# A change to a kernel

A Trainium2 kernel in raw Bass for eight cores. Each change is traced through the code before it is run; then its result is given, and at the end why.

## The inputs

From the reference program:

~~~python
kernel_name = 'mk_seq_preln_d1_jaxref_2048_1e8b78'
def setup_inputs(seed: int = 0):
    np.random.seed(seed)
    _w = jnp.asarray
    def _L0_attn_setup():
        import jax, jax.numpy as jnp
        import numpy as np
        B, S, D, H, DK, DL, DR = (2, 2048, 2048, 16, 128, 512, 64)
        EPS = 1e-06
        def _rmsnorm(x, w):
            return x * jax.lax.rsqrt(jnp.mean(x * x, axis=-1, keepdims=True) + EPS) * w
        def _rope_tables(seq_len, d):
            quarter = d // 4
            freq = (1.0 / 10000.0) ** jnp.linspace(0.0, 1.0, quarter, dtype=jnp.float32)
            freq = jnp.concatenate([freq, jnp.zeros((quarter,), jnp.float32)])
            theta = jnp.arange(seq_len, dtype=jnp.float32)[:, None] * freq[None, :]
            return (jnp.cos(theta), jnp.sin(theta))
        def _apply_rope(x, cos, sin):
            half = x.shape[-1] // 2
            x1, x2 = (x[..., :half], x[..., half:])
            c = cos[None, None, :, :]
            s = sin[None, None, :, :]
            y1 = x1 * c + x2 * s
            y2 = -x1 * s + x2 * c
            return jnp.concatenate([y1, y2], axis=-1)
        key = jax.random.key(seed)
        ks = jax.random.split(key, 9)
        w = lambda k, sh: jax.random.normal(k, sh, jnp.float32) * 0.02
        return {'x': jax.random.normal(ks[0], (B, S, D), jnp.float32), 'wq': w(ks[1], (D, H * DK)), 'w_kv_down': w(ks[2], (D, DL)), 'w_k_rope': w(ks[3], (DL, H * DR)), 'w_k_nope': w(ks[4], (DL, H * (DK - DR))), 'wv': w(ks[5], (DL, H * DK)), 'wo': w(ks[6], (H * DK, D)), 'q_norm_w': jnp.ones((DK,), jnp.float32), 'k_norm_w': jnp.ones((DK,), jnp.float32)}
    _L0_attn_in = _L0_attn_setup()
    def _L0_ffn_setup():
        import jax, jax.numpy as jnp
        import numpy as np
        D_MODEL = 2048
        D_FF = 8192
        BATCH = 4
        SEQ = 2048
        MAX_EXP = 4
        NUM_BITS = 8
        C_CHUNKS = 2
        SCALE = 0.1
        def _pow2_ternary(key, out_dim, in_dim, max_exp):
            k1, k2 = jax.random.split(key)
            t = jax.random.randint(k1, (out_dim, in_dim), -1, 2).astype(jnp.float32)
            e = jax.random.randint(k2, (out_dim, in_dim), 0, max_exp + 1).astype(jnp.float32)
            return t * jnp.exp2(-e)
        def _lookup_act(h):
            total_bits = NUM_BITS * C_CHUNKS
            qmax = 2 ** (total_bits - 1) - 1
            qmin = -2 ** (total_bits - 1)
            q = jnp.clip(jnp.round(h / SCALE), qmin, qmax)
            return jax.nn.gelu(q * SCALE)
        key = jax.random.key(seed)
        kx, k1, k2 = jax.random.split(key, 3)
        x = jax.random.normal(kx, (BATCH, SEQ, D_MODEL), dtype=jnp.float32)
        W1 = _pow2_ternary(k1, D_FF, D_MODEL, MAX_EXP)
        W2 = _pow2_ternary(k2, D_MODEL, D_FF, MAX_EXP)
        return {'x': x, 'W1': W1, 'W2': W2}
    _L0_ffn_in = _L0_ffn_setup()
    _d = {
        "L0_attn_x": _L0_attn_in["x"],
        "L0_attn_wq": _L0_attn_in["wq"],
        "L0_attn_w_kv_down": _L0_attn_in["w_kv_down"],
        "L0_attn_w_k_rope": _L0_attn_in["w_k_rope"],
        "L0_attn_w_k_nope": _L0_attn_in["w_k_nope"],
        "L0_attn_wv": _L0_attn_in["wv"],
        "L0_attn_wo": _L0_attn_in["wo"],
        "L0_attn_q_norm_w": _L0_attn_in["q_norm_w"],
        "L0_attn_k_norm_w": _L0_attn_in["k_norm_w"],
        "L0_ffn_W1": _L0_ffn_in["W1"],
        "L0_ffn_W2": _L0_ffn_in["W2"],
    }
    _x0 = _d["L0_attn_x"]
    _d["L0_attn_x"] = jax.random.normal(jax.random.fold_in(jax.random.key(seed), 1), (8, 2048, 2048), dtype=_x0.dtype)
    del _x0
    return _d
~~~

## The kernel

This version passes the check below. Parts that the changes do not touch are left out, as marked.

~~~python
import contextlib
import numpy as np
import concourse.bass as bass
import concourse.mybir as mybir
from concourse.alu_op_type import AluOpType as OP
from concourse.bass_utils import run_bass_kernel_spmd
F32 = mybir.dt.float32
BF16 = mybir.dt.bfloat16
AF = mybir.ActivationFunctionType
AX = mybir.AxisListType.X
S, D, H, DK, DL, DFF = 2048, 2048, 16, 128, 512, 8192
M32 = float(np.float32(1.5 * 2 ** 23))
M64 = float(1.5 * 2 ** 52)
PI_LO = float(np.nextafter(np.float32(np.pi), np.float32(0.0)))
INV_2PI = float(np.float32(1.0 / (2.0 * np.pi)))
C2PI_HI = 6.28125
C2PI_LO = float(2.0 * np.pi - 6.28125)
EXP_ROOM = 75.0
PERM = list(range(0, 16)) + list(range(32, 48)) + list(range(16, 32)) + list(range(48, 128))
FREQ = [float(f) for f in
        np.float32(1.0 / 10000.0) ** np.linspace(0.0, 1.0, 16, dtype=np.float32)]
BASE = 16512
R2 = BASE
R1 = R2 + 65536
R34 = R1 + 65792
MISC = R34 + 65536
def steps():
    out = []
    for g in range(4):
        for qb in range(4):
            for hh in range(4):
                for kt in range(4 * qb + 4):
                    out.append((g, qb, hh, kt))
    return out
STEPS = steps()
NPAIR = 320
NIT = 646
UNIT_END = [n for n, (g, qb, hh, kt) in enumerate(STEPS) if kt == 4 * qb + 3]
def unit_of(n):
    g, qb, hh, kt = STEPS[n]
    return g * 16 + qb * 4 + hh
def diag_of(n):
    g, qb, hh, kt = STEPS[n]
    return kt - 4 * qb
DIAG_UPTO = [sum(1 for q in range(p + 1) if diag_of(2 * q) >= 0) for p in range(NPAIR)]
COL0 = [256 if diag_of(2 * p) == 2 else 0 for p in range(NPAIR)]
def out_bank(h):
    return 4 + h % 3
def kb_of(i):
    if i < 6:
        return (-26, -22, -18, -14, -6, -2)[i]
    if i < 8:
        return 2 + 6 * (i - 6)
    if i < 16:
        return 16 + 8 * (i - 8)
    return 80 + 9 * (i - 16)
def k_at(i, first, second, third, fourth=None):
    if i < 6:
        return kb_of(i) + first
    if i < 8:
        return kb_of(i) + second
    return kb_of(i) + (third if i < 16 or fourth is None else fourth)
KB = {kb_of(i): i for i in range(64)}
V_AT = {k_at(i, 2, 4, 5): i for i in range(64)}
VE_AT = {k_at(i, 3, 5, 6): i for i in range(64)}
RED_AT = {k_at(i, 3, 6, 7): i for i in range(64)}
NORM_AT = {k_at(i, 6, 9, 11): i for i in range(64)}
def k_tr(i):
    return k_at(i, 8, 12, 15, 16)
IT0 = -28
QKV0 = 57
def its_of(n):
    return range(IT0 + 4 * (n - QKV0), IT0 + 4 * (n - QKV0) + 4)
TSEQ = sorted([(k_tr(i), 0, i) for i in range(64)] +
              [(UNIT_END[u] + 8, 1, u) for u in range(64)])
TIDX = {(kind, i): e for e, (it, kind, i) in enumerate(TSEQ)}
TAT = {}
for _e, (_it, _kind, _i) in enumerate(TSEQ):
    TAT.setdefault(_it, []).append((_kind, _i))
ORDER7 = sorted([(it, 0, "K", i) for it, i in KB.items()] + [(it, 1, "V", i) for it, i in V_AT.items()] +
                [(k_tr(i), 2, "T", i) for i in range(6, 64)])
LAST7 = {ORDER7[e][2:]: ORDER7[e - 1][2:] for e in range(1, len(ORDER7))}
QSEQ = [(r // 8, 8 * hf + r % 8) for hf in range(2) for r in range(16)] + \
       [(g, tc) for g in (2, 3) for tc in range(16)]
QEND = [max(n for n in range(64) if QSEQ[n][0] == g) for g in range(4)]
TILES = []
# ... lines 87 to 90 left out
TPOS = {x: m for m, x in enumerate(TILES)}
QBANK = [TPOS["q", n] % 4 for n in range(64)]
LBANK = [TPOS["l", i] % 4 for i in range(16)]
LN_TR = {m: m + 2 for m in range(6)} | {9 + 2 * k: 8 + k for k in range(8)}
LN_PREP = {m: m + 3 for m in range(5)} | {6 + 2 * k: 8 + k for k in range(8)}
LN_STAT = {m - 1: c for m, c in LN_PREP.items() if m >= 1}
NPRE, NRING = 4, 12
def w_index(tb, part, k):
    return tb * 128 + part * 64 + k
def a_pos(fc):
    if fc < 16:
        return 32 + fc
    if fc < 48:
        return fc - 16
    return fc
def build_nc():
    nc = bass.Bass("TRN2", target_bir_lowering=False)
    def din(name, shape):
        return nc.dram_tensor(name, shape, F32, kind="ExternalInput").ap()
# ... lines 110 to 121 left out
    out_h = nc.dram_tensor("out", [S, D], F32, kind="ExternalOutput").ap()
    w1b_h = nc.dram_tensor("w1b", [64, 128, 2048], BF16, kind="Internal").ap()
    w2b_h = nc.dram_tensor("w2b", [64, 128, 2048], BF16, kind="Internal").ap()
    x2_h = nc.dram_tensor("x2s", [S, D], F32, kind="Internal").ap()
    def sb(name, shape, dt, off):
        return nc.alloc_sbuf_tensor_at(name, [128] + shape, dt, offset=off).ap()
    qT = sb("qT", [16, 2048], BF16, R2)
    xa = [sb(f"xa{i}", [2048], F32, R2 + 32768 + 8192 * i) for i in range(3)]
# ... lines 130 to 140 left out
    tb_one = sb("tb_one", [4], F32, R2 + 9216)
    ln1T = sb("ln1T", [16, 16, 128], BF16, R1)
    kT = [sb("kT0", [4, 2048], BF16, R1), sb("kT1", [4, 2048], BF16, R1 + 32896)]
    vt = [sb("v0", [16, 4, 129], BF16, R1 + 16384), sb("v1", [16, 4, 129], BF16, R1 + 49280)]
    xd = [sb(f"xd{i}", [2048], F32, R1 + 8192 * i) for i in range(3)]
    lnd = [sb(f"lnd{i}", [2048], BF16, R1 + 24576 + 4096 * i) for i in range(2)]
    act = sb("act", [64, 512], BF16, R1)
    wpre = [sb(f"wpre{i}", [2048], BF16, R1 + 49152 + 4096 * i) for i in range(NPRE)]
    latT = sb("latT", [4, 2048], BF16, R34)
    wkv = sb("wkv", [16, 512], BF16, R34 + 16384)
    wk = sb("wk", [4, 2048], BF16, R34 + 16384)
    wq = [sb("wq0", [16, 512], BF16, R34 + 32768), sb("wq1", [16, 512], BF16, R34 + 49152)]
    wv = sb("wv", [4, 2048], BF16, R34 + 32768)
    wo = [sb("wo0", [16, 512], BF16, R34 + 49152)] + \
         [sb(f"wo{i}", [16, 512], BF16, R34 + 16384 * (i - 1)) for i in range(1, 4)]
    wr = [sb(f"wr{i}", [2048], BF16, R34 + 4096 * i) for i in range(NRING)]
    xr = [sb(f"xr{i}", [512], F32, R34 + 49152 + 2048 * i) for i in range(8)]
    ident = sb("ident", [128], BF16, MISC)
    tri = sb("tri", [128], BF16, MISC + 256)
    ck = sb("ck", [16, 16], F32, MISC + 512)
    sk = sb("sk", [16, 16], F32, MISC + 1536)
    Z = MISC + 2560
    cq = sb("cq", [16, 2, 16], F32, Z)
    sq = sb("sq", [16, 2, 16], F32, Z + 2048)
    pt = [sb(f"pt{i}", [1024], BF16, (Z, Z + 2048, Z + 7168)[i]) for i in range(3)]
    qn = [sb(f"qn{i}", [4, 128], BF16, Z + 4096 + 1024 * i) for i in range(2)]
    avt = [sb(f"avt{i}", [4, 128], BF16, Z + 4096 + 1024 * i) for i in range(2)]
    rt1 = sb("rt1", [4, 2, 16], F32, Z + 6144)
    rt2 = sb("rt2", [4, 2, 16], F32, Z + 6656)
    ktoka = [sb(f"ktoka{i}", [4, 128], BF16, R1 + 32896 + 1024 * i) for i in range(2)]
    ktokb = [sb(f"ktokb{i}", [4, 128], BF16, R34 + 49152 + 1024 * i) for i in range(4)]
    ktok = [ktoka[i % 2] if i < 6 else ktokb[i % 4] for i in range(64)]
    KFREE = [None if i < 2 or 6 <= i < 10 else i - 2 if i < 6 else i - 4 for i in range(64)]
    ksq = sb("ksq", [4, 128], F32, Z + 9216)
    t1 = [sb(f"t1{i}", [512], F32, Z + 2048 * i) for i in range(2)]
    t2 = [sb(f"t2{i}", [512], F32, Z + 4096 + 2048 * i) for i in range(2)]
    V0 = Z + 11264
    sqj = sb("sqj", [4, 128], BF16, V0 + 1056)
    bn = [sb(f"bn{i}", [4, 6], F32, V0 + 0 + 96 * i) for i in range(2)]
    mv = [sb(f"mv{i}", [2], F32, V0 + 192 + 32 * i) for i in range(2)]
    sd = [sb(f"sd{i}", [1], F32, V0 + 256 + 32 * i) for i in range(2)]
    rr = [sb(f"rr{i}", [1], F32, V0 + 320 + 32 * i) for i in range(2)]
    nm = [sb(f"nm{i}", [1], F32, V0 + 384 + 32 * i) for i in range(2)]
    qss = [sb(f"qss{i}", [4], F32, V0 + 448 + 32 * i) for i in range(2)]
    qsd = [sb(f"qsd{i}", [4], F32, V0 + 512 + 32 * i) for i in range(2)]
    qr = [sb(f"qr{i}", [4], F32, V0 + 576 + 32 * i) for i in range(2)]
    kss = [sb(f"kss{i}", [4], F32, V0 + 640 + 32 * i) for i in range(2)]
    krs = [sb(f"krs{i}", [4], F32, V0 + 704 + 32 * i) for i in range(2)]
    rl = sb("rl", [4], F32, V0 + 768)
    kwc = sb("kwc", [1], F32, V0 + 800)
    qwc = sb("qwc", [1], F32, V0 + 832)
    nb = sb("nb", [1], F32, V0 + 864)
    eps1 = sb("eps1", [1], F32, V0 + 896)
    eps2 = sb("eps2", [1], F32, V0 + 928)
    epsq = sb("epsq", [1], F32, V0 + 960)
    half = sb("half", [4], F32, V0 + 992)
    kms = sb("kms", [4], F32, V0 + 1024)
    qwb = sb("qwb", [128], F32, Z + 7168)
    kwb = sb("kwb", [128], F32, Z + 7680)
    qkm = sb("qkm", [2], F32, Z + 8192)
    bnd = sb("bnd", [1], F32, Z + 8224)
    def view(ap, off, dims):
        return bass.AP(ap.tensor, ap.offset + off, [[ap.ap[0][0], 128]] + dims)
    with contextlib.ExitStack() as stk:
        spair = [stk.enter_context(nc.psum_tensor(f"s{i}", [128, 1024], F32))[:, :]
                 for i in range(2)]
        bank = [spair[i // 2][:, 512 * (i % 2):512 * (i % 2) + 512] for i in range(4)] + \
               [stk.enter_context(nc.psum_tensor(f"b{i}", [128, 512], F32))[:, :]
                for i in range(4, 8)]
        bankh = [b.bitcast(BF16) for b in bank]
        def sem(name):
            return stk.enter_context(nc.semaphore(name))
        def sems(name, n):
            return [stk.enter_context(nc.semaphore(f"{name}{i}")) for i in range(n)]
# ... lines 215 to 227 left out
        d_o = sems("d_o", 8)
        s_fill = sem("s_fill")
        s_cst = sem("s_cst")
        s_ang = sem("s_ang")
# ... lines 232 to 254 left out
        s_qn = sem("s_qn")
        s_qro = sem("s_qro")
        s_qT = sem("s_qT")
        s_qE = sem("s_qE")
        s_K = sem("s_K")
        s_V = sem("s_V")
        s_kc = sem("s_kc")
        s_ksq = sem("s_ksq")
        s_kred = sem("s_kred")
        s_kms = sem("s_kms")
        s_krs = sem("s_krs")
        s_kro = sem("s_kro")
        s_vE = sem("s_vE")
        s_T = sem("s_T")
        s_TE = sem("s_TE")
        s_S = sem("s_S")
        s_exp = sem("s_exp")
        s_msk = sem("s_msk")
        s_av = sem("s_av")
        s_avE = sem("s_avE")
        s_wo = sem("s_wo")
        s_woE = sem("s_woE")
        s_w = sem("s_w")
        s_f1a = sem("s_f1a")
        s_f1b = sem("s_f1b")
        s_gel = sem("s_gel")
        s_f2 = sem("s_f2")
        s_f2E = sem("s_f2E")
        def sync_prog(sy):
# ... lines 284 to 286 left out
            for c in range(1, 16):
                if c == 1:
                    sy.wait_ge(d_xa[0], 16)
                elif c == 2:
                    sy.wait_ge(d_xa[1], 16)
                else:
                    sy.wait_ge(s_ln, c - 2)
                sy.dma_start(out=xa[c % 3], in_=x_h[c * 128:(c + 1) * 128, :]
                             ).then_inc(d_xa[c % 3], 16)
            sy.wait_ge(s_av, 480)
            for c in range(3):
                sy.dma_start(out=xd[c], in_=x_h[c * 128:(c + 1) * 128, :]).then_inc(d_xd[c], 16)
            sy.wait_ge(d_c[0], 128)
            sy.wait_ge(s_av, 640)
            for w in range(NPRE):
                sy.dma_start(out=wpre[w], in_=w1b_h[w]).then_inc(d_wp[w], 16)
# ... lines 303 to 335 left out
        def gpsimd_prog(g):
            def load_cast(out, in_, sm):
                g.dma_start(out=out, in_=in_, max_dma_last_dim=8192).then_inc(sm, 16)
            def cast_batch(b):
                if b >= 3:
                    g.wait_ge(d_c[b - 3], 128)
                src, dst, k0 = (w1_h, w1b_h, 8 * b) if b < 8 else (w2_h, w2b_h, 8 * (b - 8))
                for k in range(k0, k0 + 8):
                    g.dma_start(out=dst[k], in_=src[k]).then_inc(d_c[b], 16)
            def load_halves(out, in_, sm):
                for p in range(2):
                    load_cast(out[:, 8 * p:8 * p + 8, :], in_[:, 8 * p:8 * p + 8, :], sm)
            load_halves(wq[0], wq_h[0], d_wq[0])
            g.iota(tb_pos, pattern=[[128, 16]], base=0, channel_multiplier=1,
                   allow_small_or_imprecise_dtypes=True)
            for f in range(16):
                g.memset(tb_fr[:, f:f + 1], FREQ[f])
            g.memset(tb_one, 1.0)
            g.memset(eps1, 1e-5)
            g.memset(eps2, 1e-7)
            g.memset(epsq, 1e-6)
            g.memset(half, -0.5)
            g.memset(ident, 1.0)
            g.memset(tri, 1.0).then_inc(s_fill, 1)
            g.wait_ge(s_fill, 1)
            g.affine_select(ident, ident, pattern=[[-1, 128]], compare_op=OP.is_equal, fill=0.0,
                            base=0, channel_multiplier=1)
            g.affine_select(tri, tri, pattern=[[1, 128]], compare_op=OP.is_ge, fill=0.0,
                            base=0, channel_multiplier=-1).then_inc(s_cst, 1)
            g.wait_ge(d_sm, 64)
            g.memset(qwc[0:32, :], 1.0).then_inc(s_cst, 1)
            g.wait_ge(d_wq[0], 32)
            load_halves(wkv, wkv_h, d_kv)
            g.wait_ge(d_kv, 32)
            load_halves(wq[1], wq_h[1], d_wq[1])
            g.wait_ge(s_ln, 14)
            g.wait_ge(d_xa[0], 16 * 6)
# ... lines 373 to 388 left out
            g.wait_ge(s_Q, 57)
            g.memset(vt[0][:, :, :, 128:129], 1.0).then_inc(s_ones, 1)
            def key_part(it):
                if it - 1 in KB:
                    i = KB[it - 1]
                    g.wait_ge(s_kc, i + 1)
                    if i >= 1:
                        g.wait_ge(s_kred, i)
                    g.tensor_tensor(ksq, ktok[i], ktok[i], OP.mult).then_inc(s_ksq, 1)
                if it - 1 in RED_AT:
                    i = RED_AT[it - 1]
                    g.wait_ge(s_kred, i + 1)
                    g.tensor_scalar(kms, kss[i % 2], 128.0 * 1e-6, None, OP.add).then_inc(s_kms, 1)
                    g.wait_ge(s_kms, i + 1)
                    g.tensor_tensor(krs[i % 2], kms, half, OP.pow).then_inc(s_krs, 1)
            for it in range(IT0, 0):
                key_part(it)
            g.wait_ge(s_Q, 64)
            g.memset(vt[1][:, :, :, 128:129], 1.0).then_inc(s_ones, 1)
            for it in range(0, NIT):
                key_part(it)
                if it % 43 == 20 and 5 + it // 43 < 16:
                    cast_batch(5 + it // 43)
                if it == 522:
                    g.wait_ge(s_T, TIDX[0, 63] + 1)
                    g.wait_ge(s_V, 64)
                    for q in range(4):
                        load_cast(wo[q], wo_h[q], d_wo[q])
        def rope(v, buf, ct, st, tc):
            xv = view(buf, 0, [[128, 4], [16, 2], [1, 16]])
            v.tensor_tensor(rt1, xv, ct, OP.mult)
            v.tensor_tensor(rt2, xv, st, OP.mult)
            v.drain()
            v.tensor_tensor(buf[:, :, 0:16], rt1[:, :, 0, :], rt2[:, :, 1, :], OP.add)
            return v.tensor_tensor(buf[:, :, 16:32], rt1[:, :, 1, :], rt2[:, :, 0, :], OP.subtract)
        def vector_prog(v):
            v.wait_ge(s_cst, 1)
            v.tensor_scalar(tb_one[:, 1:2], tb_one[:, 0:1], M64, -M64, OP.add, OP.add)
            v.tensor_tensor(tb_ang, view(tb_pos, 0, [[1, 16], [0, 16]]),
                            view(tb_fr, 0, [[0, 16], [1, 16]]), OP.mult)
            v.drain()
            ang = view(tb_ang, 0, [[1, 256]])
            v.tensor_scalar(tb_one[:, 2:3], tb_one[:, 1:2], -1.0, 1.0, OP.mult, OP.add)
            v.tensor_scalar(tb_u, ang, INV_2PI, None, OP.mult)
            v.drain()
            v.tensor_scalar(tb_a, tb_u, M32, -M32, OP.add, OP.add)
            v.tensor_scalar(tb_b, tb_u, M64, -M64, OP.add, OP.add)
            v.drain()
            v.scalar_tensor_tensor(tb_k, tb_a, tb_one[:, 2:3], tb_b, OP.mult, OP.add)
            v.drain()
            v.scalar_tensor_tensor(tb_a, tb_k, -C2PI_HI, ang, OP.mult, OP.add)
            v.drain()
            v.scalar_tensor_tensor(tb_b, tb_k, -C2PI_LO, tb_a, OP.mult, OP.add)
            v.drain()
            v.tensor_scalar(tb_r, tb_b, PI_LO, -PI_LO, OP.min, OP.max).then_inc(s_ang, 1)
            def stats(c):
                v.wait_ge(d_xa[c % 3], 16 * (c // 3 + 1))
                for j in range(4):
                    v.bn_stats(bn[c % 2][:, j, :], xa[c % 3][:, 512 * j:512 * j + 512])
                v.drain()
                v.bn_aggr(mv[c % 2], bn[c % 2]).then_inc(s_st, 1)
            def factors(c):
                v.wait_ge(s_sd, c + 1)
                v.reciprocal(rr[c % 2], sd[c % 2])
                v.drain()
                v.scalar_tensor_tensor(nm[c % 2], mv[c % 2][:, 0:1], -1.0, rr[c % 2],
                                       OP.mult, OP.mult).then_inc(s_rn, 1)
            def ln_copy(c):
                v.wait_ge(s_lT, 2 * c + 1)
                v.tensor_copy(view(ln1T, c * 2048, [[1, 1024]]), bankh[6]).then_inc(s_lE, 1)
# ... lines 459 to 474 left out
            def bound_squared():
                v.tensor_tensor(qwb, qwb, qwb, OP.mult)
                v.tensor_tensor(kwb, kwb, kwb, OP.mult)
                v.drain()
                v.tensor_reduce(qkm[:, 0:1], qwb, axis=AX, op=OP.max)
                v.tensor_reduce(qkm[:, 1:2], kwb, axis=AX, op=OP.max)
                v.drain()
                v.tensor_tensor(bnd, qkm[:, 0:1], qkm[:, 1:2], OP.mult).then_inc(s_bnd, 1)
            def exp_bias():
                v.wait_ge(s_bsq, 1)
                v.tensor_scalar(nb, nb, -1.0, EXP_ROOM, OP.mult, OP.add)
                v.drain()
                v.tensor_scalar(nb, nb, 0.0, None, OP.min).then_inc(s_nb, 1)
            def q_post(n):
                g, tc = QSEQ[n]
                v.wait_ge(s_qsd, n + 1)
                v.reciprocal(qr[n % 2], qsd[n % 2])
                v.drain()
                if n >= 2:
                    v.wait_ge(s_qT, n - 1)
                v.tensor_tensor(qn[n % 2], view(bank[QBANK[n]], 0, [[128, 4], [1, 128]]),
                                view(qr[n % 2], 0, [[1, 4], [0, 128]]), OP.mult).then_inc(s_qn, 1)
                v.drain()
                rope(v, qn[n % 2], view(cq, tc * 32, [[0, 4], [16, 2], [1, 16]]),
                     view(sq, tc * 32, [[0, 4], [16, 2], [1, 16]]), tc).then_inc(s_qro, 1)
            def q_copy(n):
                g, tc = QSEQ[n]
                v.wait_ge(s_qT, n + 1)
                v.tensor_scalar(qT[:, 4 * g:4 * g + 4, tc * 128:(tc + 1) * 128],
                                view(bankh[4 + n % 2], 0, [[128, 4], [1, 128]]), qwc, None,
                                OP.mult).then_inc(s_qE, 1)
            def key_part(it):
                if it in VE_AT:
                    i = VE_AT[it]
                    g, kt = i // 16, i % 16
                    if g >= 2 and kt == 0:
                        v.wait_ge(s_av, 160 * (g - 1))
                    v.wait_ge(s_V, i + 1)
                    if i == 0:
                        v.wait_ge(s_Q, 57)
                    if i == 16:
                        v.wait_ge(s_Q, 64)
                    v.tensor_copy(vt[g % 2][:, kt, :, 0:128],
                                  view(bank[7], 0, [[128, 4], [1, 128]])).then_inc(s_vE, 1)
                if it in RED_AT:
                    i = RED_AT[it]
                    v.wait_ge(s_ksq, i + 1)
                    v.tensor_reduce(kss[i % 2], ksq, axis=AX, op=OP.add).then_inc(s_kred, 1)
                if it in NORM_AT:
                    i = NORM_AT[it]
                    v.wait_ge(s_krs, i + 1)
                    v.tensor_tensor(ktok[i], ktok[i],
                                    view(krs[i % 2], 0, [[1, 4], [0, 128]]), OP.mult)
                    v.drain()
                    tc = i % 16
                    rope(v, ktok[i], view(ck, tc * 16, [[0, 4], [0, 2], [1, 16]]),
                         view(sk, tc * 16, [[0, 4], [0, 2], [1, 16]]), tc).then_inc(s_kro, 1)
            def key_copy(i):
                g, kt = i // 16, i % 16
                v.wait_ge(s_T, TIDX[0, i] + 1)
                v.tensor_scalar(kT[g % 2][:, :, kt * 128:(kt + 1) * 128],
                                view(bankh[6 if i < 6 else 7], 0, [[128, 4], [1, 128]]), kwc, None,
                                OP.mult).then_inc(s_TE, 1)
            def out_copy(u):
                g, qb, hh = u // 16, u // 4 % 4, u % 4
                v.wait_ge(s_T, TIDX[1, u] + 1)
                v.tensor_copy(qT[:, 4 * g + hh, qb * 512:(qb + 1) * 512],
                              bankh[out_bank(2 * u + 1)][:, 0:512]).then_inc(s_TE, 1)
            def key_steps(its):
                for it in its:
                    key_part(it)
                    for kind, i in TAT.get(it, []):
                        key_copy(i)
# ... lines 548 to 551 left out
            v.wait_ge(s_cst, 2)
            for m, (kind, n) in enumerate(TILES):
                if m in LN_PREP:
                    factors(LN_PREP[m])
# ... lines 556 to 563 left out
                if m in LN_TR:
                    ln_copy(LN_TR[m])
                if kind == "q":
                    if n == 32:
                        bound_squared()
                    if n == 34:
                        exp_bias()
                    if n >= QKV0:
                        key_steps(its_of(n)[2:4])
            def av_out(u):
                b = [bank[out_bank(2 * u)], bank[out_bank(2 * u + 1)]]
                if u >= 2:
                    v.wait_ge(s_T, TIDX[1, u - 2] + 1)
                else:
                    v.wait_ge(s_qT, 64)
                v.wait_ge(s_av, UNIT_END[u] + 1)
                for p in range(2):
                    v.reciprocal(rl[:, 2 * p:2 * p + 2], view(b[p], 128, [[129, 2]]))
                v.drain()
                for p in range(2):
                    v.tensor_tensor(avt[u % 2][:, 2 * p:2 * p + 2, :],
                                    view(b[p], 0, [[129, 2], [1, 128]]),
                                    view(rl, 2 * p, [[1, 2], [0, 128]]), OP.mult
                                    ).then_inc(s_avE, 1)
            def mask(p):
                c0 = COL0[p]
                tiles = view(pt[p % 3], c0, [[640, 2], [1, 128]])
                v.wait_ge(s_exp, p + 1)
                v.tensor_tensor(tiles, tiles, view(tri, 0, [[0, 2], [1, 128]]), OP.mult
                                ).then_inc(s_msk, 1)
            for it in range(0, NIT):
                if it < 2:
                    q_copy(62 + it)
                p = (it - 3) // 2
                if it % 2 == 1 and 0 <= p < NPAIR and diag_of(2 * p) >= 0:
                    mask(p)
                if it - 5 in UNIT_END:
                    av_out(unit_of(it - 5))
                key_part(it)
                for kind, i in TAT.get(it, []):
                    if kind == 0:
                        key_copy(i)
                    else:
                        out_copy(i)
            def factors2(c):
                v.wait_ge(s_r2, c + 1)
                v.reciprocal(rr[c % 2], sd[c % 2])
                v.drain()
                v.scalar_tensor_tensor(nm[c % 2], mv[c % 2][:, 0:1], -1.0, rr[c % 2],
                                       OP.mult, OP.mult).then_inc(s_n2, 1)
            def ln_copy2(c):
                for p in range(2):
                    v.wait_ge(s_T2, 2 * c + p + 1)
                    v.tensor_copy(qT[:, 8 * p:8 * p + 8, c * 128:(c + 1) * 128],
                                  view(bankh[6 + p], 0, [[128, 8], [1, 128]])).then_inc(s_E2, 1)
            for c in range(16):
                v.wait_ge(d_xd[c % 3], 16 * (c // 3 + 1))
                for dq in range(4):
                    wi = 4 * c + dq
                    v.wait_ge(s_wo, wi + 1)
                    xs = xd[c % 3][:, 512 * dq:512 * dq + 512]
                    v.tensor_tensor(xs, bank[wi % 4], xs, OP.add).then_inc(s_woE, 1)
                    v.drain()
                    v.bn_stats(bn[c % 2][:, dq, :], xs)
# ... lines 628 to 634 left out
            def f1_out(tb, fc):
                k = tb * 64 + fc
                v.wait_ge(s_w, w_index(tb, 0, fc) + 1)
                v.tensor_scalar(t1[k % 2], bank[4 * (tb % 2) + fc % 4], M32, -M32, OP.add, OP.add
                                ).then_inc(s_f1a, 1)
                v.drain()
                if k >= 2:
                    v.wait_ge(s_gel, k - 1)
                v.tensor_scalar(t2[k % 2], t1[k % 2], 32767.0, -32768.0, OP.min, OP.max
                                ).then_inc(s_f1b, 1)
# ... lines 645 to 660 left out
        def scalar_prog(s):
# ... lines 662 to 668 left out
            def root(c):
                s.wait_ge(s_st, c + 1)
                s.activation(sd[c % 2], mv[c % 2][:, 1:2], AF.Sqrt, bias=eps1).then_inc(s_sd, 1)
            def apply(c):
                s.wait_ge(s_rn, c + 1)
                if c >= 2:
                    s.wait_ge(s_lT, 2 * (c - 2) + 2)
                s.activation(lna[c % 2], xa[c % 3], AF.Identity, scale=rr[c % 2], bias=nm[c % 2]
                             ).then_inc(s_ln, 1)
            def ln_copy(c):
                s.wait_ge(s_lT, 2 * c + 2)
                s.activation(view(ln1T, c * 2048 + 1024, [[1, 1024]]), bankh[7], AF.Copy
                             ).then_inc(s_lF, 1)
# ... lines 682 to 690 left out
            def key_part(it):
                if it in KB:
                    i = KB[it]
                    s.wait_ge(s_K, i + 1)
                    if i == 0:
                        s.wait_ge(s_Q, 57)
                    if KFREE[i] is not None:
                        s.wait_ge(s_T, TIDX[0, KFREE[i]] + 1)
                    s.activation(view(ktok[i], 0, [[1, 512]]), bank[7], AF.Copy
                                 ).then_inc(s_kc, 1)
            def latent_copy(i):
                tb, dl = i // 4, i % 4
                s.wait_ge(s_lat, i + 1)
                s.activation(latT[:, dl, tb * 512:tb * 512 + 512], bank[LBANK[i]], AF.Copy
                             ).then_inc(s_latE, 1)
            def q_root(n):
                s.wait_ge(s_Q, n + 1)
                if n >= 2:
                    s.wait_ge(s_qn, n - 1)
                for hh in range(4):
                    a = s.activation(sqj[:, hh, :], bank[QBANK[n]][:, hh * 128:(hh + 1) * 128],
                                     AF.Square, accum_out=qss[n % 2][:, hh:hh + 1])
                a.then_inc(s_qss, 1)
                s.wait_ge(s_qss, n + 1)
                s.activation(qsd[n % 2], qss[n % 2], AF.Sqrt, scale=1.0 / 128.0, bias=epsq
                             ).then_inc(s_qsd, 1)
# ... lines 717 to 736 left out
            s.wait_ge(s_nb, 1)
            s.wait_ge(s_qro, 64)
            for it in range(0, NIT):
                if it % 2 == 0 and it // 2 < NPAIR:
# ... lines 741 to 743 left out
                    s.activation(view(pt[p % 3], COL0[p], cols), view(spair[p % 2], COL0[p], cols),
                                 AF.Exp, bias=nb).then_inc(s_exp, 1)
                key_part(it)
            for c in range(16):
# ... lines 748 to 767 left out
        def tensor_prog(t):
            def ln_t(c):
                t.wait_ge(s_ln, c + 1)
                for p in range(2):
                    if c >= 1:
                        t.wait_ge(s_lE if p == 0 else s_lF, c)
                    for i in range(8):
                        dc = 8 * p + i
                        tr = t.transpose(bankh[6 + p][:, i * 128:(i + 1) * 128],
                                         lna[c % 2][:, dc * 128:(dc + 1) * 128], ident)
                    tr.then_inc(s_lT, 1)
            def bank_free(m):
                if m >= 4:
                    kind, k = TILES[m - 4]
                    if kind == "q":
                        t.wait_ge(s_qn, k + 1)
                    else:
                        t.wait_ge(s_latE, k + 1)
            def latent(tb, dl):
                i = tb * 4 + dl
                bank_free(TPOS["l", i])
                for dc in range(16):
                    mm = t.matmul(bank[LBANK[i]], wkv[:, dc, dl * 128:(dl + 1) * 128],
                                  ln1T[:, 4 * tb:4 * tb + 4, dc, :],
                                  start=(dc == 0), stop=(dc == 15))
                mm.then_inc(s_lat, 1)
            def q_mm(n, part=range(16)):
                g, tc = QSEQ[n]
# ... lines 796 to 804 left out
                if part[-1] == 15:
                    mm.then_inc(s_Q, 1)
            def q_t(n):
                t.wait_ge(s_qro, n + 1)
                if n >= 2:
                    t.wait_ge(s_qE, n - 1)
                for hh in range(4):
                    tr = t.transpose(bankh[4 + n % 2][:, hh * 128:(hh + 1) * 128],
                                     qn[n % 2][:, hh, :], ident)
                tr.then_inc(s_qT, 1)
            def bank7_free(kind, i):
                was, j = LAST7[kind, i]
                if was == "K":
                    t.wait_ge(s_kc, j + 1)
                elif was == "V":
                    t.wait_ge(s_vE, j + 1)
                else:
                    t.wait_ge(s_TE, TIDX[0, j] + 1)
            def key_part(it):
                if it in KB:
                    i = KB[it]
                    if i == 0:
                        t.wait_ge(d_wk, 16)
                        t.wait_ge(s_latE, 16)
                        t.wait_ge(s_lE, 16)
                        t.wait_ge(s_lF, 16)
                    else:
                        bank7_free("K", i)
                    g, kt = i // 16, i % 16
                    for dl in range(4):
                        mm = t.matmul(bank[7], latT[:, dl, kt * 128:(kt + 1) * 128],
                                      wk[:, dl, g * 512:(g + 1) * 512],
                                      start=(dl == 0), stop=(dl == 3))
                    mm.then_inc(s_K, 1)
                if it in V_AT:
                    i = V_AT[it]
                    if i == 0:
                        t.wait_ge(d_wv, 16)
                    bank7_free("V", i)
                    g, kt = i // 16, i % 16
                    for dl in range(4):
                        mm = t.matmul(bank[7], latT[:, dl, kt * 128:(kt + 1) * 128],
                                      wv[:, dl, g * 512:(g + 1) * 512],
                                      start=(dl == 0), stop=(dl == 3))
                    mm.then_inc(s_V, 1)
            def key_t(i):
                if i >= 6:
                    bank7_free("T", i)
                elif i >= 1:
                    t.wait_ge(s_TE, TIDX[0, i - 1] + 1)
                t.wait_ge(s_kro, i + 1)
                for hh in range(4):
                    tr = t.transpose(bankh[6 if i < 6 else 7][:, hh * 128:(hh + 1) * 128],
                                     ktok[i][:, hh, :], ident)
                tr.then_inc(s_T, 1)
            def out_t(u):
                t.wait_ge(s_avE, 2 * u + 2)
                for qc in range(4):
                    tr = t.transpose(bankh[out_bank(2 * u + 1)][:, qc * 128:(qc + 1) * 128],
                                     avt[u % 2][:, qc, :], ident)
                tr.then_inc(s_T, 1)
            def key_steps(its):
                for it in its:
                    key_part(it)
                    for kind, i in TAT.get(it, []):
                        key_t(i)
            t.wait_ge(s_cst, 1)
            for c in range(2):
                ln_t(c)
            for m, (kind, n) in enumerate(TILES):
                if kind == "l":
                    if n == 0:
                        t.wait_ge(d_kv, 32)
                    latent(n // 4, n % 4)
                elif n < QKV0:
                    q_mm(n)
                else:
# ... lines 882 to 884 left out
                if m in LN_TR:
                    ln_t(LN_TR[m])
                if kind == "q" and n >= 2:
                    q_t(n - 2)
                if kind == "q" and n >= QKV0:
                    key_steps(its_of(n)[2:4])
            t.wait_ge(s_ones, 2)
            def score(p):
                c0 = COL0[p]
                for n in (2 * p, 2 * p + 1):
                    g, qb, hh, kt = STEPS[n]
                    if hh == 0 and kt >= 4 * qb:
                        t.wait_ge(s_TE, TIDX[0, 16 * g + kt] + 1)
                    if n == 480:
                        t.wait_ge(s_qE, 64)
                    if n % 2 == 0:
                        if p >= 2:
                            t.wait_ge(s_exp, p - 1)
                        else:
                            t.wait_ge(s_qn, 62 + 2 * p)
                    mm = t.matmul(bank[n % 4][:, c0:512], kT[g % 2][:, hh, kt * 128:(kt + 1) * 128],
                                  qT[:, 4 * g + hh, qb * 512 + c0:(qb + 1) * 512],
                                  start=True, stop=True)
                mm.then_inc(s_S, 1)
            def out_bank_free(h):
                if h < 2:
                    t.wait_ge(s_qE, 64)
                elif h == 2:
                    t.wait_ge(s_TE, TIDX[0, 5] + 1)
                elif h % 2 == 0:
                    t.wait_ge(s_TE, TIDX[1, (h - 4) // 2] + 1)
                else:
                    t.wait_ge(s_avE, h - 2)
            def weigh(n):
                g, qb, hh, kt = STEPS[n]
                u, j, p = unit_of(n), diag_of(n), n // 2
                if hh == 0 and kt >= 4 * qb:
                    t.wait_ge(s_vE, 16 * g + kt + 1)
                if j >= 0:
                    t.wait_ge(s_msk, DIAG_UPTO[p])
                else:
                    t.wait_ge(s_exp, p + 1)
                for qc in range(max(j, 0), 4):
                    h = 2 * u + qc // 2
                    if kt == 0 and qc % 2 == 0:
                        out_bank_free(h)
                    c = 512 * (n % 2) + qc * 128
                    mm = t.matmul(bank[out_bank(h)][:, (qc % 2) * 129:(qc % 2) * 129 + 129],
                                  pt[p % 3][:, c:c + 128], vt[g % 2][:, kt, hh, :],
                                  start=(kt == 0 and qc % 2 == 0), stop=(j == qc and qc % 2 == 1))
                mm.then_inc(s_av, 1)
            for it in range(0, NIT):
                if it % 2 == 0 and it // 2 < NPAIR:
                    score(it // 2)
                if it < 2:
                    q_t(62 + it)
                if it % 2 == 1 and 0 <= (it - 5) // 2 < NPAIR:
                    weigh(it - 5)
                    weigh(it - 4)
# ... lines 944 to 949 left out
            def wo_mm(c, dq):
                wi = 4 * c + dq
                if c == 0:
                    t.wait_ge(d_wo[dq], 16)
                if wi == 0:
                    t.wait_ge(s_exp, NPAIR)
                if wi >= 4:
                    t.wait_ge(s_woE, wi - 3)
                for h in range(16):
                    mm = t.matmul(bank[wi % 4], qT[:, h, c * 128:(c + 1) * 128], wo[dq][:, h, :],
                                  start=(h == 0), stop=(h == 15))
                mm.then_inc(s_wo, 1)
            def ln_t2(c):
                t.wait_ge(s_a2, c + 1)
                if c == 0:
                    t.wait_ge(s_avE, 128)
                for p in range(2):
                    if c >= 1:
                        t.wait_ge(s_E2, 2 * (c - 1) + p + 1)
                    for i in range(8):
                        dc = 8 * p + i
                        tr = t.transpose(bankh[6 + p][:, i * 128:(i + 1) * 128],
                                         lnd[c % 2][:, dc * 128:(dc + 1) * 128], ident)
                    tr.then_inc(s_T2, 1)
# ... lines 974 to 982 left out
            def wait_weight(w):
                if w < NPRE:
                    t.wait_ge(d_wp[w], 16)
                    return wpre[w]
                r = w - NPRE
                t.wait_ge(d_w[r % NRING], 16 * (r // NRING + 1))
                return wr[r % NRING]
            def f1_mm(tb, fc):
# ... lines 991 to 1000 left out
                for dc in range(16):
                    mm = t.matmul(bank[4 * (tb % 2) + fc % 4], wt[:, dc * 128:(dc + 1) * 128],
                                  qT[:, dc, tb * 512:(tb + 1) * 512],
                                  start=(dc == 0), stop=(dc == 15))
                mm.then_inc(s_w, 1)
            def f2_bank_free(tb, dq, tcl):
                if dq == 0:
                    if tb == 0:
                        t.wait_ge(s_E2, 32)
                    else:
                        t.wait_ge(s_f2E, ((tb - 1) * 4 + 3) * 4 + tcl + 1)
                elif dq == 1:
                    t.wait_ge(s_f1a, tb * 64 + 61 + tcl)
                else:
                    t.wait_ge(s_f2E, (tb * 4 + dq - 2) * 4 + tcl + 1)
            def f2_mm(tb, dq, fq):
# ... lines 1017 to 1019 left out
                def one(fs, tcl):
                    fc = fq * 4 + fs
                    if fc == 0:
                        f2_bank_free(tb, dq, tcl)
                    if dq == 0 and tcl == 0:
                        t.wait_ge(s_gel, tb * 64 + fc + 1)
                    col = a_pos(fc)
                    return t.matmul(bank[b0 + tcl], act[:, col, tcl * 128:(tcl + 1) * 128],
                                    wt[:, fs * 512:(fs + 1) * 512],
                                    start=(fc == 0), stop=(fc == 63))
# ... lines 1030 to 1033 left out
                else:
                    for tcl in range(4):
                        for fs in range(4):
                            mm = one(fs, tcl)
                        if tcl < 3:
                            mm.then_inc(s_f2, 1)
                mm.then_inc(s_w, 1)
            for tb in range(4):
                for fc in range(64):
# ... lines 1043 to 1055 left out
_NC_CACHE = None
def kernel(L0_attn_x, L0_attn_wq, L0_attn_w_kv_down, L0_attn_w_k_rope,
# ... lines 1058 to 1084 left out
    if _NC_CACHE is None:
        _NC_CACHE = build_nc()
# ... lines 1087 to 1091 left out
~~~

## The check

Each version is built for the chip and then run in the instruction-level simulator with its race detector on. The run must end, and the outputs must be finite and agree with the reference within bounds. A version can fail by a data race, a semaphore race, a deadlock, NaN or inf, wrong values, a read of memory that it has not written, or a refusal by the build. The simulator fills memory that was never written with NaN and refuses most reads of bytes that still belong to an earlier tile.

## Change 1, to the kernel above

~~~diff
--- before.py
+++ after.py
@@ -42,8 +42,8 @@
 def diag_of(n):
     g, qb, hh, kt = STEPS[n]
     return kt - 4 * qb
-DIAG_UPTO = [sum(1 for q in range(p + 1) if diag_of(2 * q) >= 0) for p in range(NPAIR)]
 COL0 = [256 if diag_of(2 * p) == 2 else 0 for p in range(NPAIR)]
+MASKED = -30000.0
 def out_bank(h):
     return 4 + h % 3
 def kb_of(i):
@@ -51,22 +51,20 @@
         return (-26, -22, -18, -14, -6, -2)[i]
     if i < 8:
         return 2 + 6 * (i - 6)
+    if i < 12:
+        return 17 + 8 * (i - 8)
     if i < 16:
-        return 16 + 8 * (i - 8)
-    return 80 + 9 * (i - 16)
-def k_at(i, first, second, third, fourth=None):
-    if i < 6:
-        return kb_of(i) + first
-    if i < 8:
-        return kb_of(i) + second
-    return kb_of(i) + (third if i < 16 or fourth is None else fourth)
+        return 50 + 10 * (i - 12)
+    return 90 + 19 * (i - 16) // 2
+def k_at(i, first, second, third):
+    return kb_of(i) + (first if i < 6 else second if i < 8 else third)
 KB = {kb_of(i): i for i in range(64)}
 V_AT = {k_at(i, 2, 4, 5): i for i in range(64)}
 VE_AT = {k_at(i, 3, 5, 6): i for i in range(64)}
-RED_AT = {k_at(i, 3, 6, 7): i for i in range(64)}
-NORM_AT = {k_at(i, 6, 9, 11): i for i in range(64)}
+RED_AT = {k_at(i, 3, 6, 8): i for i in range(64)}
+NORM_AT = {k_at(i, 4, 7, 9): i for i in range(64)}
 def k_tr(i):
-    return k_at(i, 8, 12, 15, 16)
+    return k_at(i, 8, 13, 15 if i < 12 else 18)
 IT0 = -28
 QKV0 = 57
 def its_of(n):
@@ -156,7 +154,7 @@
     wr = [sb(f"wr{i}", [2048], BF16, R34 + 4096 * i) for i in range(NRING)]
     xr = [sb(f"xr{i}", [512], F32, R34 + 49152 + 2048 * i) for i in range(8)]
     ident = sb("ident", [128], BF16, MISC)
-    tri = sb("tri", [128], BF16, MISC + 256)
+    negm = sb("negm", [128], BF16, MISC + 256)
     ck = sb("ck", [16, 16], F32, MISC + 512)
     sk = sb("sk", [16, 16], F32, MISC + 1536)
     Z = MISC + 2560
@@ -168,6 +166,8 @@
     rt1 = sb("rt1", [4, 2, 16], F32, Z + 6144)
     rt2 = sb("rt2", [4, 2, 16], F32, Z + 6656)
     ktoka = [sb(f"ktoka{i}", [4, 128], BF16, R1 + 32896 + 1024 * i) for i in range(2)]
+    krt = [[sb(f"krt{j}{i}", [4, 2, 16], F32, at + 512 * j) for j in range(2)]
+           for i, at in enumerate((R1 + 34944, Z + 6144))]
     ktokb = [sb(f"ktokb{i}", [4, 128], BF16, R34 + 49152 + 1024 * i) for i in range(4)]
     ktok = [ktoka[i % 2] if i < 6 else ktokb[i % 4] for i in range(64)]
     KFREE = [None if i < 2 or 6 <= i < 10 else i - 2 if i < 6 else i - 4 for i in range(64)]
@@ -194,7 +194,7 @@
     eps2 = sb("eps2", [1], F32, V0 + 928)
     epsq = sb("epsq", [1], F32, V0 + 960)
     half = sb("half", [4], F32, V0 + 992)
-    kms = sb("kms", [4], F32, V0 + 1024)
+    kms = [sb(f"kms{i}", [4], F32, V0 + 1024 + 1056 * i) for i in range(2)]
     qwb = sb("qwb", [128], F32, Z + 7168)
     kwb = sb("kwb", [128], F32, Z + 7680)
     qkm = sb("qkm", [2], F32, Z + 8192)
@@ -263,13 +263,14 @@
         s_kred = sem("s_kred")
         s_kms = sem("s_kms")
         s_krs = sem("s_krs")
+        s_kno = sem("s_kno")
+        s_krp = sem("s_krp")
         s_kro = sem("s_kro")
         s_vE = sem("s_vE")
         s_T = sem("s_T")
         s_TE = sem("s_TE")
         s_S = sem("s_S")
         s_exp = sem("s_exp")
-        s_msk = sem("s_msk")
         s_av = sem("s_av")
         s_avE = sem("s_avE")
         s_wo = sem("s_wo")
@@ -356,11 +357,11 @@
             g.memset(epsq, 1e-6)
             g.memset(half, -0.5)
             g.memset(ident, 1.0)
-            g.memset(tri, 1.0).then_inc(s_fill, 1)
+            g.memset(negm, 0.0).then_inc(s_fill, 1)
             g.wait_ge(s_fill, 1)
             g.affine_select(ident, ident, pattern=[[-1, 128]], compare_op=OP.is_equal, fill=0.0,
                             base=0, channel_multiplier=1)
-            g.affine_select(tri, tri, pattern=[[1, 128]], compare_op=OP.is_ge, fill=0.0,
+            g.affine_select(negm, negm, pattern=[[1, 128]], compare_op=OP.is_ge, fill=MASKED,
                             base=0, channel_multiplier=-1).then_inc(s_cst, 1)
             g.wait_ge(d_sm, 64)
             g.memset(qwc[0:32, :], 1.0).then_inc(s_cst, 1)
@@ -395,12 +396,26 @@
                     if i >= 1:
                         g.wait_ge(s_kred, i)
                     g.tensor_tensor(ksq, ktok[i], ktok[i], OP.mult).then_inc(s_ksq, 1)
-                if it - 1 in RED_AT:
-                    i = RED_AT[it - 1]
-                    g.wait_ge(s_kred, i + 1)
-                    g.tensor_scalar(kms, kss[i % 2], 128.0 * 1e-6, None, OP.add).then_inc(s_kms, 1)
+                if it in NORM_AT:
+                    i = NORM_AT[it]
+                    tc = i % 16
+                    r1, r2 = krt[0 if i < 6 else 1]
+                    kv = view(ktok[i], 0, [[128, 4], [16, 2], [1, 16]])
                     g.wait_ge(s_kms, i + 1)
-                    g.tensor_tensor(krs[i % 2], kms, half, OP.pow).then_inc(s_krs, 1)
+                    g.tensor_tensor(krs[i % 2], kms[i % 2], half, OP.pow).then_inc(s_krs, 1)
+                    g.wait_ge(s_krs, i + 1)
+                    g.tensor_tensor(ktok[i], ktok[i], view(krs[i % 2], 0, [[1, 4], [0, 128]]),
+                                    OP.mult).then_inc(s_kno, 1)
+                    g.wait_ge(s_kno, i + 1)
+                    if i == 6:
+                        g.wait_ge(s_qro, 64)
+                    g.tensor_tensor(r1, kv, view(ck, tc * 16, [[0, 4], [0, 2], [1, 16]]), OP.mult)
+                    g.tensor_tensor(r2, kv, view(sk, tc * 16, [[0, 4], [0, 2], [1, 16]]), OP.mult
+                                    ).then_inc(s_krp, 1)
+                    g.wait_ge(s_krp, i + 1)
+                    g.tensor_tensor(ktok[i][:, :, 0:16], r1[:, :, 0, :], r2[:, :, 1, :], OP.add)
+                    g.tensor_tensor(ktok[i][:, :, 16:32], r1[:, :, 1, :], r2[:, :, 0, :],
+                                    OP.subtract).then_inc(s_kro, 1)
             for it in range(IT0, 0):
                 key_part(it)
             g.wait_ge(s_Q, 64)
@@ -409,7 +424,7 @@
                 key_part(it)
                 if it % 43 == 20 and 5 + it // 43 < 16:
                     cast_batch(5 + it // 43)
-                if it == 522:
+                if it == 557:
                     g.wait_ge(s_T, TIDX[0, 63] + 1)
                     g.wait_ge(s_V, 64)
                     for q in range(4):
@@ -520,15 +535,11 @@
                     i = RED_AT[it]
                     v.wait_ge(s_ksq, i + 1)
                     v.tensor_reduce(kss[i % 2], ksq, axis=AX, op=OP.add).then_inc(s_kred, 1)
-                if it in NORM_AT:
-                    i = NORM_AT[it]
-                    v.wait_ge(s_krs, i + 1)
-                    v.tensor_tensor(ktok[i], ktok[i],
-                                    view(krs[i % 2], 0, [[1, 4], [0, 128]]), OP.mult)
                     v.drain()
-                    tc = i % 16
-                    rope(v, ktok[i], view(ck, tc * 16, [[0, 4], [0, 2], [1, 16]]),
-                         view(sk, tc * 16, [[0, 4], [0, 2], [1, 16]]), tc).then_inc(s_kro, 1)
+                    if i >= 2:
+                        v.wait_ge(s_krs, i - 1)
+                    v.tensor_scalar(kms[i % 2], kss[i % 2], 128.0 * 1e-6, None, OP.add
+                                    ).then_inc(s_kms, 1)
             def key_copy(i):
                 g, kt = i // 16, i % 16
                 v.wait_ge(s_T, TIDX[0, i] + 1)
@@ -570,35 +581,26 @@
                         exp_bias()
                     if n >= QKV0:
                         key_steps(its_of(n)[2:4])
-            def av_out(u):
-                b = [bank[out_bank(2 * u)], bank[out_bank(2 * u + 1)]]
-                if u >= 2:
+            def av_out(u, p):
+                b = bank[out_bank(2 * u + p)]
+                if p == 0 and u >= 2:
                     v.wait_ge(s_T, TIDX[1, u - 2] + 1)
-                else:
+                elif p == 0:
                     v.wait_ge(s_qT, 64)
-                v.wait_ge(s_av, UNIT_END[u] + 1)
-                for p in range(2):
-                    v.reciprocal(rl[:, 2 * p:2 * p + 2], view(b[p], 128, [[129, 2]]))
+                v.wait_ge(s_av, UNIT_END[u] + (1 if p == 1 else -1))
+                v.reciprocal(rl[:, 2 * p:2 * p + 2], view(b, 128, [[129, 2]]))
                 v.drain()
-                for p in range(2):
-                    v.tensor_tensor(avt[u % 2][:, 2 * p:2 * p + 2, :],
-                                    view(b[p], 0, [[129, 2], [1, 128]]),
-                                    view(rl, 2 * p, [[1, 2], [0, 128]]), OP.mult
-                                    ).then_inc(s_avE, 1)
-            def mask(p):
-                c0 = COL0[p]
-                tiles = view(pt[p % 3], c0, [[640, 2], [1, 128]])
-                v.wait_ge(s_exp, p + 1)
-                v.tensor_tensor(tiles, tiles, view(tri, 0, [[0, 2], [1, 128]]), OP.mult
-                                ).then_inc(s_msk, 1)
+                v.tensor_tensor(avt[u % 2][:, 2 * p:2 * p + 2, :],
+                                view(b, 0, [[129, 2], [1, 128]]),
+                                view(rl, 2 * p, [[1, 2], [0, 128]]), OP.mult
+                                ).then_inc(s_avE, 1)
             for it in range(0, NIT):
                 if it < 2:
                     q_copy(62 + it)
-                p = (it - 3) // 2
-                if it % 2 == 1 and 0 <= p < NPAIR and diag_of(2 * p) >= 0:
-                    mask(p)
+                if it - 3 in UNIT_END:
+                    av_out(unit_of(it - 3), 0)
                 if it - 5 in UNIT_END:
-                    av_out(unit_of(it - 5))
+                    av_out(unit_of(it - 5), 1)
                 key_part(it)
                 for kind, i in TAT.get(it, []):
                     if kind == 0:
@@ -902,9 +904,13 @@
                             t.wait_ge(s_exp, p - 1)
                         else:
                             t.wait_ge(s_qn, 62 + 2 * p)
+                    j = diag_of(n)
                     mm = t.matmul(bank[n % 4][:, c0:512], kT[g % 2][:, hh, kt * 128:(kt + 1) * 128],
                                   qT[:, 4 * g + hh, qb * 512 + c0:(qb + 1) * 512],
-                                  start=True, stop=True)
+                                  start=True, stop=(j < 0))
+                    if j >= 0:
+                        mm = t.matmul(bank[n % 4][:, 128 * j:128 * j + 128], ident, negm,
+                                      start=False, stop=True)
                 mm.then_inc(s_S, 1)
             def out_bank_free(h):
                 if h < 2:
@@ -920,10 +926,7 @@
                 u, j, p = unit_of(n), diag_of(n), n // 2
                 if hh == 0 and kt >= 4 * qb:
                     t.wait_ge(s_vE, 16 * g + kt + 1)
-                if j >= 0:
-                    t.wait_ge(s_msk, DIAG_UPTO[p])
-                else:
-                    t.wait_ge(s_exp, p + 1)
+                t.wait_ge(s_exp, p + 1)
                 for qc in range(max(j, 0), 4):
                     h = 2 * u + qc // 2
                     if kt == 0 and qc % 2 == 0:
~~~

### Trace

1. The diff, in order.
 - `DIAG_UPTO` goes; `MASKED = -30000.0` is new.
 - `kb_of`, `k_at`, `RED_AT`, `NORM_AT` and `k_tr` are re-timed (bank 7, bank 6, `s_T`, `s_TE` order).
 - `tri` becomes `negm`, same bytes.
 - `krt` is new at R1+34944 and Z+6144.
 - `kms` becomes two buffers.
 - `s_kno` and `s_krp` are new; `s_msk` goes.
 - Pool takes over the pow, the key normalisation and the key rope; the vector engine takes `kms`.
 - The `wo` load moves from it 522 to 557.
 - `av_out` is split per half, and `mask` goes.
 - `score` adds an accumulating `ident`/`negm` matmul; `weigh` waits on `s_exp` only.

2. Schedule values. kb for i=0..7 is -26, -22, -18, -14, -6, -2, 2, 8; i=8..11 gives 17, 25, 33, 41; i=12..15 gives 50, 60, 70, 80. Then `90 + 19 * (i - 16) // 2` gives 90, 99, 109, 118, ..., 536 for i=63. `k_tr`: -18, -14, -10, -6, 2, 6, 15, 21, 32, 40, 48, 56, 68, 78, 88, 98, 108, 117, ..., 554.

3. Are keys in time for `score`? It waits `s_TE` when hh is 0 and kt >= 4*qb, before the same iteration's transposes. Key 7 is needed at it 22 (n=23): T at 21. Key 11 at it 58 (n=59): T at 56. Key 15 at 110: 98. Key 19 at 162: 136. Key 27 at 218: 194+18=212. Key 55 at 502: 478. Key 59 at 538: 516. Key 63 at 590: 554. Each precedes its use.

4. Does bank 7 cross over? Around i=11: T10 at 48, K12 at 50, V12 at 55, T11 at 56. `bank7_free("T", 11)` waits `s_vE` for V12; the vector engine at it 56 runs `key_part` (VE12 = 56) before its TAT loop, so it supplies that. K18 at 109 follows T16 at 108; K17 at 99 follows T15 at 98. `LAST7` is recomputed from the same tables, so the waits follow. Tensor's TAT call in the main loop is in left-out lines, not changed by the diff.

5. Pool chain. At it, `ksq` for the next key runs before NORM. For i=8, NORM is at 26 and `ksq` 9 is also at 26: it needs `s_kc` 10 (scalar, it 25) and `s_kred` 9 (vector, RED 8 at 25). Neither depends on NORM 8. For i=6: RED 8, NORM 9, with `ksq` 7 at 9 needing `s_kc` 8 and `s_kred` 7, both from it 8. RED i waits `s_krs >= i - 1`, met by NORM i-2, which is at an earlier iteration: RED 7 at 14 against NORM 5 at 2, RED 8 at 25 against NORM 6 at 9. No cycle appears.

6. Are Pool's same-engine dependencies ordered? pow, then `s_krs`; multiply, then `s_kno`; the two products, with `s_krp` on the second; then the two combines, with `s_kro` on the second. The Trainium skill's GPSIMD page warns that consecutive Pool instructions do not order different cores, but each core works on its own 16 partitions in sequence, and all reads here stay in their own partitions. The unsignalled first product therefore precedes the second on each core, and the second's completion covers all eight cores. The in-place multiply of `ktok[i]` follows the `ksq` read through `s_ksq`, `s_kred`, `s_kms`. Tensor reads `ktok` after `s_kro`, and the scalar engine refills a slot only after the transpose of the key four earlier.

7. Buffers. `kms[1]` is at V0+1024+1056 = V0+2080; `sqj` is at V0+1056 for 4*128*2=1024 bytes, ending exactly there. In bytes: R2 16512, R1 82048, R34 147840, MISC 213376, Z 215936, V0 227200; `kms[1]` ends at 229296, under 224 KiB = 229376. Its overwrite is gated by `s_krs`. `kss` is now read and rewritten by one engine, with a drain in between.

8. `krt` for i<6 covers R1+34944 to 35968, right after `ktoka`, inside `ln1T` chunk 8 (32768 to 36864). Is that chunk still read? QSEQ 56 is (3, 8), the last use; Pool waits `s_Q` 57. `kT1` covers it later: `key_copy(16)` waits `s_T`, and tensor had waited `s_kro` by then. The second pair, Z+6144 and Z+6656, is `rt1`/`rt2`; `if i == 6: g.wait_ge(s_qro, 64)` ends the vector rope's use. `ck` and `sk` have their writer in left-out lines; Pool reads them after waits on `s_kc` and `s_kms`, long after the setup, and no printed line rewrites them.

9. Mask values. `negm` keeps 0 where f - p >= 0 and takes -30000 elsewhere; score output has keys on partitions and queries on columns, so query < key is masked. `ident.T @ negm` is `negm`. j=0..3 writes columns 128j to 128j+128, inside c0:512 because c0 is 256 for j=2,3. `start=True` sets the bits over c0:512, so the second matmul adds there (the Trainium skill's PSUM page states that rule). exp of about -30000 is 0, finite. The old block multiplied the same 128-column triangles. Is reading columns whose own matmul had stop=False a trouble? `weigh` already ends its groups with a stop on other columns of the bank, and the skill says `last_mm` has no effect. Both operands are SBUF bf16, ready by `s_cst`.

10. Waits lost with `mask`: the vector wait on `s_exp` and the tensor wait on `s_msk`. Tensor now reads `pt` after `s_exp` p+1, and its only writer is the scalar engine. The scalar engine's `pt` reuse guard sits in left-out lines that the diff does not touch; vector writes to `pt` are gone, so nothing else needs ordering there.

11. Split `av_out`. Half 0 holds qc 0 and 1, whose last contribution is j=1 at n = UNIT_END-2; the wait is `UNIT_END[u] - 1`, which counts exactly that step. Unit 0: UNIT_END 3, wait 2, n=0 and 1 done. Later weighs of the unit start at qc 2, in bank 2u+1, so there is no bank conflict. The bank of 2u is next claimed by h=2u+3, waiting `s_avE` 2u+1, exactly half 0's increment. h=2u+2 uses the third bank and waits `s_TE` of out u-1. Timing: weigh of UNIT_END-2 at it UNIT_END+2, half 0 at +3, half 1 at +5, `out_t` at +8 on `s_avE` 2u+2. `avt` reuse waits T of u-2, at UNIT_END+0 for four-step units. Order of increments stays 2u+1, 2u+2. Last unit: 639 gives 642 and 644, under 646.

12. `wo` at 557: Pool's last NORM is at 545 and T63 at 554, so its `s_T` and `s_V` waits can be met, and `ktokb`, aliased by `wo0`, is finished. `kT` for g=2 is rewritten at it 260 after `s_T`, long after scores of g=0 ended at 159; VE32 at 248 waits `s_av` 160, met at 163.

13. Forecast: no fault was found. The riskiest new access is half 0's early read of the output bank, closed by `s_av` at UNIT_END-1 together with `out_bank_free`'s `s_avE` h-2; next is Pool's use of `rt1`/`rt2` bytes, closed by the `s_qro` 64 wait. The remaining doubt lies in left-out lines. A pass is expected.

Verdict before the run: it passes the check (chance of passing: 86 in 100).

### Result

The version passed the check. It also gave the right result on a Trainium2 chip.

## Why change 1 passed

A near version deadlocked:

~~~text
DeadlockException: Deadlock detected!
simulate(): machine quiescent with 5 timeline(s) still parked — deadlock:
  Core 0: PE waits for DVE, DVE waits for PE.
  Core 0: PE is stuck at I-11322 (EventSemaphore, just before kernel.py:859): s_vE (Sem209) is 8 and must be >= 9. DVE I-3668 (TensorCopy, kernel.py:532) would add 1, but comes 3 instructions after I-3665, where DVE is stuck; 55 more instructions would add to it.
  Core 0: DVE is stuck at I-3665 (EventSemaphore, just before kernel.py:546): s_T (Sem210) is 10 and must be >= 11. PE I-11327 (Matmult, kernel.py:859) would add 1, but comes 5 instructions after I-11322, where PE is stuck; 117 more instructions would add to it.
[cut]
~~~

From that version to this one:

~~~diff
--- before.py
+++ after.py
@@ -53,5 +53,5 @@
         return 2 + 6 * (i - 6)
     if i < 12:
-        return 16 + 8 * (i - 8)
+        return 17 + 8 * (i - 8)
     if i < 16:
         return 50 + 10 * (i - 12)
~~~

The easiest place to break is the order of key 7's transpose and key 8's value product, which share `bank[7]`. Here `return 17 + 8 * (i - 8)` puts K8 at 17, so V8 is at 22 and its copy VE8 at 23. T7 is at 8 + 13 = 21. On PE, T7 therefore precedes V8 and, for the bank, waits only for K8's copy; V8 then waits for T7's copy.

In the near version, `16 + 8 * (i - 8)` puts V8 at 21 as well. `ORDER7` sorts V (1) before T (2), so `bank7_free("T", 7)` waits `s_vE` for V8: 9. VE8 stands at 22, while DVE at 21 first meets `key_copy(7)`, which waits `s_T` for T7. Ten transposes precede it: keys 0 to 6 and the outputs at 11, 15 and 19, so the wait is 11. The message gives exactly these values: `s_vE` 8 of 9, `s_T` 10 of 11, each engine parked before the instruction that the other needs.

The passing kernel before the change also had V8 at 21, but its `k_tr` gave 8 + 12 = 20 for T7. The rule comes from the code's own tables and waits: on in-order engines, T must not share the iteration of a V on the same bank when that V's copy is one later.

The trace in hindsight. The forecast was right. Step 4 came closest to the deciding place: it tested i=11 (V12 at 55, VE12 and T11 at 56) and two K crossings, and these recount correctly, but it left out the one where the near version stopped, T7 at 21 against V8 at 22. In the near version T11 also ties with V12, at 55, so the one changed line removes both ties. "so the waits follow" does not show freedom from a cycle: the near version's table was recomputed the same way and deadlocked.

Step 8 names `key_copy(16)` for the bytes of `krt`; that copy writes the first 256 bytes of each head row, and R1+34944 to 35968 belongs to keys 24 to 27. The conclusion stands.

Three smaller statements are inexact. Step 1 says that Pool takes over the pow, but Pool already ran it before the change. Step 6's "the key four earlier" holds from key 10 on: `KFREE` makes keys 2 to 5 wait for the key two earlier, and keys 6 to 9 for none. Step 12's 159 is the last step index of g=0; its score is at iteration 158. None of these changes the forecast.

Step 10's reuse guard for `pt`, and step 4's main-loop transposes, rested on left-out lines. The result settles these doubts.

To carry over. When a software-pipelined schedule is re-timed, tabulate each pair of stages that share a bank at every boundary between spacing rules, and check same-iteration ties against the order in which both engines issue the work and its copy.
